# A change to a kernel

A Trainium2 kernel in raw Bass. Each change is traced through the code before it is run; then its result is given, and at the end why.

## The inputs

From the reference program:

~~~python
kernel_name = 'mk_adaln_d2_jaxref_r4_f7faf7'
~~~

The reference program's inputs, by name, type and shape:

~~~text
L0_attn_x: float32 [8, 512, 256]
L0_attn_Wqkv: float32 [768, 256]
L0_attn_Wproj: float32 [256, 256]
L0_attn_bproj: float32 [256]
L0_ffn_centroids: float32 [8, 256]
L0_ffn_ln_g: float32 [8, 256]
L0_ffn_ln_b: float32 [8, 256]
L0_ffn_w1: float32 [8, 1024, 256]
L0_ffn_b1: float32 [8, 1024]
L0_ffn_w2: float32 [8, 256, 1024]
L0_ffn_b2: float32 [8, 256]
L0_c: float32 [8, 256]
L0_wmod: float32 [256, 1536]
L1_attn_Wq: float32 [256, 256]
L1_attn_Wk: float32 [256, 256]
L1_attn_Wv: float32 [256, 256]
L1_attn_Wfc: float32 [256, 256]
L1_ffn_Wg: float32 [256, 8]
L1_ffn_W1: float32 [8, 256, 512]
L1_ffn_W2: float32 [8, 512, 256]
L1_c: float32 [8, 256]
L1_wmod: float32 [256, 1536]
~~~

## The kernel

This version passes the check below. Parts that the changes do not touch are left out, as marked.

~~~python
from contextlib import ExitStack
import numpy as np
import concourse.bass as bass
from concourse import mybir
ALU = mybir.AluOpType
ACT = mybir.ActivationFunctionType
AX = mybir.AxisListType
F32 = mybir.dt.float32
I32 = mybir.dt.int32
U32 = mybir.dt.uint32
P = 128
B, S, D = 8, 512, 256
T = B * S
NT = T // P
TB = S // P
C = D // P
H, HD = 16, 16
E = 8
F0, F1 = 1024, 512
NTILE = NT + E - 1
CAP = T // E
DEEP = 6
LN_EPS = 1e-5
ATT_EPS = 1e-6
PROB_BITS = 30
SA, CA, GA, SB_, CB, GB = range(6)
def constants():
    p = np.arange(P)
    ident = np.eye(P)
    before = (p[:, None] < p[None, :])
# ... lines 31 to 40 left out
N_CONST = 4 * P + E + E * NT + 2 * H + P + NTILE + NT + P
def two_layer_kernel(nc, a):
    ctx = ExitStack()
    with ctx:
        def sbuf(name, cols, dt=F32):
            return ctx.enter_context(nc.sbuf_tensor(name, [P, cols], dt))
        def sem(name):
            return ctx.enter_context(nc.semaphore(name))
        x = sbuf("x", NT * D)
        rows = sbuf("rows", NT * D)
        wlo = sbuf("wlo", 16384)
        whi = sbuf("whi", 16384)
        cst = sbuf("cst", N_CONST)
        vs = sbuf("vs", TB * C * (P + 1))
        key = sbuf("key", NT * E)
# ... lines 56 to 58 left out
        modT = sbuf("modT", 2 * 2 * C * B)
# ... lines 60 to 63 left out
        small = sbuf("small", 96)
        extra = sbuf("extra", 4 * P)
        proj_bias = sbuf("proj_bias", D + C * E)
        eps_t = sbuf("eps_t", 1)
        idx = [sbuf(f"idx{i}", 1, I32) for i in range(2)]
        psall = ctx.enter_context(nc.psum_tensor("psall", [P, 8 * 512], F32))
        ps = [psall[:, i * 512:(i + 1) * 512] for i in range(8)]
        x3 = x[:, :].rearrange("p (t d) -> p t d", d=D)
        rows3 = rows[:, :].rearrange("p (t d) -> p t d", d=D)
        key3 = key[:, :].rearrange("p (t e) -> p t e", e=E)
        modT4 = modT[:, :].rearrange("p (l j b) -> p l j b", l=2, b=B)
        vs4 = vs[:, :].rearrange("p (k c n) -> p k c n", k=TB, c=C)
        ident, before, ones, blocks = (cst[:, i * P:(i + 1) * P] for i in range(4))
# ... lines 77 to 85 left out
        class Carve:
            def __init__(self, region):
                self.region, self.at = region, 0
            def __call__(self, cols, dt=F32):
                ap = self.region[:, self.at:self.at + cols]
                self.at += cols
                assert self.at <= self.region.shape[1], self.at
                return ap if dt is F32 else ap.bitcast(dt)
# ... lines 94 to 100 stand in the diff
                self.eng, self.sem, self.base, self.n, self.off = eng, sem(name), 0, 0, 0
            def put(self, ins):
                ins.then_inc(self.sem, 1)
                self.n += 1
                return ins
            def sync(self):
                self.eng.wait_ge(self.sem, self.off + (self.base + self.n))
            def do(self, ins):
                self.put(ins)
                self.sync()
            def loop(self, i, per):
                self.base, self.n, self.off, self.per = self.base + self.n, 0, i * per, per
            def end(self, times):
                assert self.n == self.per, f"marks in the body: {self.n}, not {self.per}"
                self.base, self.n, self.off = self.base + self.n * times, 0, 0
        def settle(eng):
            eng.nop(nofuse=True)
        def bc_mid(ap, n):
# ... lines 119 to 189 stand in the diff
        wproj = cv(C * D).rearrange("p (c n) -> p c n", c=C)
        cent = proj_bias[:, D:D + C * E].rearrange("p (c e) -> p c e", c=C)
        bproj = proj_bias[:, 0:D]
# ... lines 193 to 207 left out
        stat_sets = [(st[:, :], mv[:, :], rstd[:, :])] + [
            (small[:, o:o + 6 * TB], small[:, o + 6 * TB:o + 8 * TB], small[:, o + 8 * TB:o + 9 * TB]) for o in (0, 9 * TB)]
        mod_rows4 = mod_d.rearrange("b (l j d) -> b l j d", l=2, d=D)
        def load_modbc(eng, parts):
            for n, (l, j) in enumerate(parts):
                eng.dma_start(modbc[:, :, n, :],
# ... lines 214 to 226 stand in the diff
                step(s)
                if ch:
                    ch.end(B - 2)
            step(B)
            step(B + 1)
        def wait_prev(eng, s, b, per=1):
            if not (isinstance(b, int) and b == 0):
                eng.wait_ge(s, b * per)
# ... lines 235 to 251 stand in the diff
                                  mod_rows4[:, l, GB, :].unsqueeze(1).broadcast_to([B, S, D])).then_inc(s_fin, 16)
                fin_b = fin_d[0][0:T, 0:2 * D].rearrange("(b k p) (h d) -> b h p k d", k=TB, p=P, h=2)
                for b in range(B):
                    eng.wait_ge(ev["n2"], b + 1)
                    eng.dma_start(fin_b[b, 0], rows3[:, b * TB:(b + 1) * TB, :]).then_inc(s_fin, 16)
                    eng.wait_ge(ev["gx"], b + 1)
                    eng.dma_start(fin_b[b, 1], x3[:, b * TB:(b + 1) * TB, :]).then_inc(s_fin, 16)
# ... lines 259 to 266 stand in the diff
                    return modbc[:, bass.ds(b, 1), j, :].broadcast_to([P, TB, D])
                def then(b, name, ins):
# ... lines 269 to 289 left out
                def norm_x(b):
                    wait_prev(eng, ev["nT"], b)
                    normalize(b, 1, [n3[:, k, :] for k in range(TB)], xk(b)).then_inc(ev["n"], 1)
                def phi_q(b):
                    eng.wait_ge(ev["eq"], b + 1)
# ... lines 295 to 298 left out
                def phi_k(b, tiles):
                    for k in tiles:
                        eng.wait_ge(ev["ek"], b * TB + (k + 1))
                        ch.do(eng.tensor_scalar(fk3[:, k, :], fk3[:, k, :], 1.0, None, ALU.min))
                        eng.scalar_tensor_tensor(fk3[:, k, :], ps[k % 2][:, 0:D], 0.0, fk3[:, k, :], ALU.max, ALU.add).then_inc(ev["phik"], 1)
# ... lines 304 to 310 left out
                def divide(b):
# ... lines 312 to 315 left out
                    for c in range(C):
                        last = eng.tensor_scalar(dens[:, c], att[:, c, :, P:PW], ATT_EPS, None, ALU.add)
                    ch.do(last)
                    ch.do(eng.reciprocal(den_sb, den_sb))
                    for c in range(C):
                        last = eng.tensor_tensor(out[:, c], att[:, c, :, 0:P].rearrange("p k (h d) -> p k h d", d=HD),
                                                 dens[:, c].unsqueeze(3).broadcast_to([P, TB, PH, HD]), ALU.mult)
# ... lines 323 to 329 stand in the diff
                    then(b, "pa", eng.tensor_tensor(h3, b_pr.rearrange("p (k d) -> p k d", d=D), bc_mid(bproj, TB), ALU.add))
                    ch.do(eng.tensor_tensor(h3, h3, mb(b, 0), ALU.mult))
                    xb = x3[:, bass.ds(b * TB, TB), :]
                    ch.do(eng.tensor_tensor(xb, xb, h3, ALU.add))
# ... lines 334 to 350 left out
                def norm_rows(b):
                    normalize(b, 3, [rows3[:, bass.ds(b * TB + k, 1), :].rearrange("p o d -> p (o d)") for k in range(TB)],
                              [h3[:, k, :] for k in range(TB)]).then_inc(ev["n2"], 1)
                def keep_scores(b):
# ... lines 355 to 365 stand in the diff
                    eng.wait_ge(ev["hTT"], b + 1)
                    eng.tensor_tensor(h3, h3, modbc[:, bass.ds(b, 1), 3, :].broadcast_to([P, TB, D]), ALU.mult).then_inc(ev["gh"], 1)
                    eng.wait_ge(ev["gh"], b + 1)
                    xb = x3[:, bass.ds(b * TB, TB), :]
                    eng.tensor_tensor(xb, xb, h3, ALU.add).then_inc(ev["gx"], 1)
                batch_pipeline(eng, [(2, add_h)])
            @block.scalar
# ... lines 373 to 378 stand in the diff
                        eng.wait_ge(ev[f"mv{which}"], b + 1)
                        var = mv_.rearrange("p (k s) -> p k s", s=2)[:, :, 1]
                        eng.activation(rs_, var, ACT.Ln, bias=eps_t[:, :]).then_inc(s_ln[which - 1], 1)
                        eng.wait_ge(s_ln[which - 1], b + 1)
                        eng.activation(rs_, rs_, ACT.Exp, scale=-0.5).then_inc(ev[f"rs{which}"], 1)
                    return stage
# ... lines 385 to 390 stand in the diff
                                              bias=modT4[:, 0, 2 * SA + c, bass.ds(b, 1)])
                    last.then_inc(ev["hT"], 1)
                def exp_q(b):
# ... lines 394 to 397 left out
                    last.then_inc(ev["eq"], 1)
                def keep_kv(tiles):
                    def stage(b):
                        for k in tiles:
                            eng.wait_ge(ev["kv"], b * TB + (k + 1))
                            if k == 0:
                                wait_prev(eng, ev["kvo"], b)
                                wait_prev(eng, ev["oT"], b)
                            eng.activation(vs4[:, k, :, 0:P], ps[k % 2][:, D:2 * D].rearrange("p (c n) -> p c n", c=C), ACT.Copy)
                            eng.activation(fk3[:, k, :], ps[k % 2][:, 0:D], ACT.Exp).then_inc(ev["ek"], 1)
                    return stage
                def copy_oT(b):
                    eng.wait_ge(ev["oT"], b + 1)
                    wait_prev(eng, ev["aff"], b)
                    for c in range(C):
                        last = eng.activation(oT[:, c, :], ps[6 + c][:, :], ACT.Copy)
                    last.then_inc(ev["oTc"], 1)
                def copy_hT(b):
                    eng.wait_ge(ev["hTT"], b + 1)
                    for c in range(C):
# ... lines 418 to 431 stand in the diff
                        for c in range(C):
                            last = eng.matmul(b_att[:, k, c * PW:(c + 1) * PW], fq3[:, c, k * P:(k + 1) * P], kvm[c], start=True, stop=True)
                    last.then_inc(ev["att"], 1)
                def turn(src, at, ready, done, freed, parts=1):
# ... lines 436 to 444 left out
                turn_n = turn(n3, 0, "n", "nT", lambda b: wait_prev(eng, ev["phik"], b, TB))
                turn_o = turn(fk3, 6, "o", "oT", lambda b: None)
                turn_h = turn(h3, 6, "h", "hTT", lambda b: eng.wait_ge(ev["oTc"], b + 1), 2)
# ... lines 448 to 453 stand in the diff
                    last.then_inc(ev["q"], 1)
                def kv_proj(b):
                    for k in range(TB):
                        if k >= 2:
                            eng.wait_ge(ev["phik"], b * TB + (k - 1))
                        for c in range(C):
# ... lines 460 to 465 stand in the diff
                        for k in range(TB):
                            last = eng.matmul(ps[2 + c][:, 0:P + 1], fk3[:, k, c * P:(c + 1) * P], vs4[:, k, c, :], start=k == 0, stop=k == TB - 1)
# ... lines 468 to 473 stand in the diff
                                              start=c == 0, stop=c == C - 1)
                    last.then_inc(ev["pr"], 1)
                def score(b):
                    eng.wait_ge(ev["hTc"], b + 1)
                    eng.wait_ge(ev["pa"], b + 1)
                    for k in range(TB):
                        for c in range(C):
                            last = eng.matmul(ps[4][:, k * E:(k + 1) * E], oT[:, c, k * P:(k + 1) * P], cent[:, c, :], start=c == 0, stop=c == C - 1)
                    last.then_inc(ev["aff"], 1)
                batch_pipeline(eng, [(2, attend), (1, turn_n), (2, turn_o), (1, q_proj), (2, project), (1, kv_proj), (1, kv_sum),
                          (2, turn_h), (2, score)])
        cv = Carve(vs)
        onehot, eqx, rank, tt = (cv(NT * E) for _ in range(4))
        cv = Carve(extra)
        incl, tmp = cv(NT * E), cv(NT * E)
        cmp = vs[:, NT * E:NT * E + (NTILE + 1) * E]
        cv = Carve(proj_bias)
        mx, amin, texp_f = cv(NT), cv(NT), cv(NTILE + 1)
# ... lines 492 to 497 left out
        cv = Carve(whi)
        NC = 3
        gtx, sel, keyE = (cv(NT * E) for _ in range(3))
        anyt, part, ngt, thr_bc = cv(NT), cv(E), cv(E), cv(P)
# ... lines 502 to 504 left out
        LOW_PART = 4
        def te(ap):
            return ap.rearrange("p (t e) -> p t e", e=E)
# ... lines 508 to 535 left out
        def invert_dve(eng, ch, layer):
# ... lines 537 to 540 left out
            eng.tensor_tensor(tile_hot, bc_last(base_f, NTILE), bc_mid(tile_at, NT), ALU.is_equal).then_inc(p_held, 1)
            eng.wait_ge(p_held, 3 * layer + 1)
            eng.tensor_tensor(held[:, :, 0:NTILE], tile_hot, bc_last(token_less_all, NTILE), ALU.mult).then_inc(p_held, 1)
            for n in range(0, NT, NT // LOW_PART):
                part = slice(n, n + NT // LOW_PART)
                eng.tensor_tensor(low_hot[:, part, :], bc_mid(count, NT // LOW_PART), bc_last(low_f[:, part], P), ALU.is_equal).then_inc(p_low, 1)
# ... lines 547 to 549 left out
        def invert_pool(eng, layer):
            eng.wait_ge(p_held, 3 * layer + 1)
            eng.tensor_tensor(held[:, :, NTILE:], tile_hot, bc_last(weight[:, :], NTILE), ALU.mult).then_inc(p_held, 1)
# ... lines 553 to 565 left out
        p_one, p_pre, p_exp, p_held, p_low, p_inv = (sem("p_" + n) for n in "one pre exp held low inv".split())
# ... lines 567 to 573 left out
        with nc.Block() as block:
            @block.sync
            def _(eng):
                eng.dma_start(whi[:, :], a["w2"]).then_inc(s_w2, 16)
                eng.dma_start(g0T, a["ln_gT"]).then_inc(s_bias, 16)
                eng.dma_start(be0T, a["ln_bT"]).then_inc(s_bias, 16)
                eng.dma_start(b1T, a["b1T"]).then_inc(s_bias, 16)
                eng.wait_ge(s_fin, 16 * (2 + 2 * B))
                eng.dma_start(b2bc, a["b2"].unsqueeze(0).broadcast_to([P, E, D])).then_inc(s_bias, 16)
            @block.vector
            def _(eng):
                ch = Chain(eng, "s_vp")
                choose(eng, ch).then_inc(p_one, 1)
                eng.wait_ge(p_exp, 1)
                ch.do(eng.tensor_scalar(weight[:, :], weight[:, :], 1.0, None, ALU.add))
                ch.do(eng.reciprocal(weight[:, :], weight[:, :]))
                eng.wait_ge(p_pre, 1)
                place(eng, ch)
                eng.wait_ge(s_fin, 16 * (2 + 2 * B))
                invert_dve(eng, ch, 0)
                eng.wait_ge(p_inv, 1)
                keep_tokens(eng, ch)
            @block.scalar
            def _(eng):
                eng.wait_ge(p_one, 1)
                eng.activation(weight[:, :], mx, ACT.Exp, scale=-1.0).then_inc(p_exp, 1)
            @block.tensor
            def _(eng):
                eng.wait_ge(p_one, 1)
                prefix_pe(eng, onehot).then_inc(p_pre, 1)
                hold_clock(eng, 32)
                invert_pe(eng, 0).then_inc(p_inv, 1)
            @block.gpsimd
            def _(eng):
                invert_pool(eng, 0)
        def wait_some(eng, s, count, each=1):
            if count > 0:
                eng.wait_ge(s, count * each)
        s_in = [sem(f"s_in{i}") for i in range(DEEP)]
        class Tile:
# ... lines 614 to 617 left out
            def after(self, n):
                return not self.static or self.j >= n
        def pipeline(eng, stages, head, count=NTILE):
            def step(i, at):
                for lag, stage in stages:
                    if not isinstance(i, int) or 0 <= at - lag < count:
                        stage(Tile(i, at - lag))
# ... lines 625 to 632 left out
        def expert_stage(tag, cv, cx, src_d, dst_d, rounds_before, w_up, w_down, nf, prep_in, hidden_act, bias_row, waits):
# ... lines 634 to 643 left out
            e_ = {n: sem(f"{tag}_{n}") for n in names.split()}
            s_st = [sem(f"{tag}_st{i}") for i in range(2)]
# ... lines 646 to 649 left out
            with nc.Block() as block:
                @block.sync
                def _(eng):
                    eng.wait_ge(e_["tin"], 3)
                    waits(eng, "sync")
                @block.gpsimd
                def _(eng):
                    def fetch_rows(j):
                        wait_some(eng, e_["sum"], j - DEEP + 1)
                        eng.indirect_dma_start(xin[j % DEEP], None, src_d, bass.IndirectOffsetOnAxis(tok_i[:, j:j + 1].bitcast(U32), 0),
                                               bounds_check=T, oob_is_err=False).then_inc(s_in[j % DEEP], 16)
                    def put_rows(j):
                        eng.wait_ge(e_["out" if normed else "sum"], j + 1)
                        eng.indirect_dma_start(dst_d, bass.IndirectOffsetOnAxis(tok_i[:, j:j + 1].bitcast(U32), 0), fout[j % 2], None,
                                               bounds_check=T - 1, oob_is_err=False).then_inc(s_st[j % 2], 16)
                    for s in range(NTILE + DEEP):
                        if s < NTILE:
                            fetch_rows(s)
                        if s >= DEEP:
                            put_rows(s - DEEP)
                    for par in range(2):
                        eng.wait_ge(s_st[par], 16 * ((NTILE + 1 - par) // 2))
# ... lines 672 to 706 left out
                def _(eng):
# ... lines 708 to 722 left out
                    def rstd(t):
                        _, mv_, rs_ = ln[t.par]
                        eng.wait_ge(e_["mv"], t.j + 1)
                        eng.activation(rs_, mv_[:, 1:2], ACT.Ln, bias=eps_t[:, :]).then_inc(e_["ln"], 1)
                        eng.wait_ge(e_["ln"], t.j + 1)
                        eng.activation(rs_, rs_, ACT.Exp, scale=-0.5).then_inc(e_["rs"], 1)
                    pipeline(eng, ([(3, rstd)] if normed else []) + [(0, act_in), (1, act_hidden)], head)
                @block.vector
                def _(eng):
# ... lines 732 to 764 left out
                    def norm_rows(t):
# ... lines 766 to 769 left out
        cv = Carve(rows)
        def waits0(eng, who):
            if who == "sync":
                eng.dma_start(wqkv1, a["wqkv1"]).then_inc(s_wa, 16)
                for k in range(TB):
                    eng.dma_start(wfc[k * 32:(k + 1) * 32].rearrange("r j n -> r (j n)"), a["wfc"]).then_inc(s_wa, 16)
                eng.dma_start(wg, a["wg"]).then_inc(s_wa, 16)
            elif who in ("vector", "scalar"):
                eng.wait_ge(s_bias, 64)
                if who == "vector":
                    eng.wait_ge(s_w1, 16)
            elif who == "down":
                eng.wait_ge(s_w2, 16)
        def prep0(eng, e, dst, bank):
            for c in range(C):
                last = eng.activation(dst[:, c * P:(c + 1) * P], bank[:, c * P:(c + 1) * P], ACT.Identity,
                                      scale=g0T[:, c, bass.ds(e, 1)], bias=be0T[:, c, bass.ds(e, 1)])
# ... lines 787 to 798 left out
        expert_stage("f0", cv, Carve(x), fin_d[0], nx_d, [0] * DEEP, wlo[:, :].rearrange("p (e c n) -> p e c n", e=E, c=C),
                     whi[:, :].rearrange("p (e f n) -> p e f n", e=E, n=D), F0 // P, prep0, relu0, bias0, waits0)
# ... lines 801 to 804 left out
        cv = Carve(whi)
# ... lines 806 to 832 left out
        def tile_steps(stages, project_steps=None):
# ... lines 834 to 840 left out
        c_ = {n: sem("c_" + n) for n in names.split()}
        s_n1 = [sem(f"s_n1{i}") for i in range(4)]
        s_hst = [sem(f"s_hst{i}") for i in range(2)]
        s_x1 = [sem(f"s_x1{i}") for i in range(2)]
        s_vst = [sem(f"s_vst{i}") for i in range(2)]
        s_vld = [sem(f"s_vld{i}") for i in range(2)]
        s_ks = [sem(f"s_ks{i}") for i in range(2)]
        s_m3 = [sem(f"s_m3{i}") for i in range(2)]
        s_ebz, s_vz = sem("s_ebz"), sem("s_vz")
        with nc.Block() as block:
            @block.sync
            def _(eng):
# ... lines 853 to 878 left out
                def load_x(t):
                    b = t // TB
                    if t % TB == 0:
                        eng.wait_ge(s_fin, 16 * (2 + 2 * B + done_by(t, LAG_XLD, LAG_H, 1)))
# ... lines 883 to 897 left out
            def _(eng):
                eng.memset(ebd[0], 0.0)
                eng.memset(ebd[1], 0.0).then_inc(s_ebz, 1)
                def mask_other(t):
                    eng.wait_ge(c_["comp"], t + 1)
                    s3 = sc[t % 3]
                    eng.tensor_tensor(s3, s3, bc_mid(pair_mask, GR), ALU.add).then_inc(c_["msk"], 1)
                def sub_max(t):
                    eng.wait_ge(c_["mx"], t + 1)
                    s3 = sc[t % 3]
                    eng.tensor_tensor(s3, s3, bc_last(mx1[t % 2], 32), ALU.subtract).then_inc(c_["sub"], 1)
                def normalize_exp(t):
                    eng.wait_ge(c_["sm"], t + 1)
                    s3 = sc[t % 3]
                    eng.tensor_tensor(s3, s3, bc_last(rs1[t % 2], 32), ALU.mult).then_inc(c_["mul"], 1)
                def add_attention(t):
                    b, k = t // TB, t % TB
                    eng.wait_ge(c_["ya"], b + 1)
                    eng.wait_ge(s_x1[b % 2], 16 * (b // 2 + 1))
                    eng.tensor_tensor(xr[b % 3][:, k, :], xr[b % 3][:, k, :], yb[:, k, :], ALU.add).then_inc(c_["xa"], 1)
                tile_steps([(LAG_ET, normalize_exp), (LAG_X, add_attention), (LAG_MX, mask_other), (LAG_MX, sub_max)])
            @block.vector
            def _(eng):
# ... lines 921 to 924 left out
                def max_scores(t):
                    eng.wait_ge(c_["msk"], t + 1)
                    eng.tensor_reduce(mx1[t % 2], sc[t % 3], AX.X, ALU.max).then_inc(c_["mx"], 1)
                def sum_exp(t):
                    eng.wait_ge(c_["ex"], t + 1)
                    ch.do(eng.tensor_reduce(rs1[t % 2], sc[t % 3], AX.X, ALU.add))
                    eng.reciprocal(rs1[t % 2], rs1[t % 2]).then_inc(c_["sm"], 1)
# ... lines 932 to 954 left out
                def norm2(t):
# ... lines 956 to 961 left out
                    eng.scalar_tensor_tensor(h1[t % 2], h1[t % 2], ln2[t % 2][2], m3[:, 2, :], ALU.mult, ALU.add).then_inc(c_["h"], 1)
# ... lines 963 to 965 left out
            def _(eng):
                s_l = sem("ca_l2")
                eng.preload_act_table_set("natural_log_exp_and_others")
                def rstd2(t):
# ... lines 970 to 972 left out
                    eng.activation(ln[2], ln[1][:, 1:2], ACT.Ln, bias=eps_t[:, :]).then_inc(s_l, 1)
                    eng.wait_ge(s_l, t + 1)
                    eng.activation(ln[2], ln[2], ACT.Exp, scale=-0.5).then_inc(c_["rs2"], 1)
                def shift_h(t):
# ... lines 977 to 980 left out
                    for c in range(C):
                        last = eng.activation(hT[b % 2][:, c, k * P:(k + 1) * P], b_T[:, c * P:(c + 1) * P], ACT.Identity,
                                              scale=modT4[:, 1, 2 * CA + c, b:b + 1], bias=modT4[:, 1, 2 * SA + c, b:b + 1])
                    last.then_inc(c_["hT"], 1)
                def keep_v(t):
                    eng.wait_ge(c_["v"], t + 1)
                    wait_some(eng, s_vst[t % 2], t // 2, 16)
                    eng.activation(vrow[t % 2], b_v, ACT.Copy).then_inc(c_["ve"], 1)
                def keep_qk(t):
# ... lines 990 to 992 left out
                    eng.activation(zqk[b % 2][:, :, 4 * i:4 * i + 4], b_qk[t % 2].rearrange("p (h t) -> p t h", h=4), ACT.Copy).then_inc(c_["qke"], 1)
# ... lines 994 to 1003 left out
                def exps(t):
                    eng.wait_ge(c_["sub"], t + 1)
                    eng.activation(sc[t % 3], sc[t % 3], ACT.Exp, scale=HD ** -0.5).then_inc(c_["ex"], 1)
                def keep_oT(t):
# ... lines 1008 to 1010 left out
                    eng.activation(oT[:, :, 32 * p:32 * p + 32], b_pv.rearrange("p (t j) -> p j t", j=HH), ACT.Copy).then_inc(c_["oT"], 1)
                def keep_h1T(t):
                    eng.wait_ge(c_["tH"], t + 1)
                    wait_some(eng, c_["lg"], t - 1)
                    eng.activation(h1T[t % 2], b_T, ACT.Copy).then_inc(c_["h1T"], 1)
                def keep_logits(t):
                    eng.wait_ge(c_["lg"], t + 1)
                    eng.activation(key3[:, t, :], b_lg, ACT.Copy).then_inc(c_["key"], 1)
                tile_steps([(LAG_MX, compact((0, 1), False)), (LAG_N, shift_h), (LAG_V, keep_v), (LAG_EX, exps), (LAG_H, keep_h1T),
                            (LAG_MX, compact((2, 3), True)), (LAG_QK, keep_qk), (LAG_PV, keep_oT), (LAG_H, keep_logits), (LAG_X, rstd2)],
                           [(LAG_MX, compact((0, 1, 2, 3), True)), (LAG_N, shift_h), (LAG_V, keep_v), (LAG_EX, exps), (LAG_QK, keep_qk),
# ... lines 1022 to 1028 stand in the diff
                    wait_some(eng, c_["key"], done_by(t, LAG_N, LAG_H, 1))
                    for c in range(C):
                        last = eng.transpose(b_T[:, c * P:(c + 1) * P], n1[t % 4][:, c * P:(c + 1) * P], ident)
# ... lines 1032 to 1060 left out
                def turn_h(t):
                    eng.wait_ge(c_["h"], t + 1)
                    wait_some(eng, c_["hT"], done_by(t, LAG_H, LAG_N))
                    wait_some(eng, c_["key"], t)
# ... lines 1065 to 1082 left out
                def logits(t):
                    eng.wait_ge(c_["h1T"], t + 1)
                    wait_some(eng, c_["key"], t)
# ... lines 1086 to 1098 left out
                                              zk[b % 2][at, tok, :].rearrange("p t h -> p (t h)"), start=True, stop=True)
                    last.then_inc(c_["ss"], 1)
# ... lines 1101 to 1108 stand in the diff
            @block.sync
            def _(eng):
                eng.dma_start(wlo[:, 0:8192], a["W1"]).then_inc(s_l1w, 16)
                eng.dma_start(wlo[:, 8192:16384], a["W2"]).then_inc(s_l1w, 16)
            @block.vector
# ... lines 1114 to 1127 stand in the diff
                    ch.do(eng.tensor_tensor(cand, now[:, 0:1].bitcast(I32).broadcast_to([P, NC]), step3, ALU.bitwise_or))
                    for n in range(NC):
                        last = eng.tensor_scalar(above[:, n, :], keyE, cand_f[:, n:n + 1], None, ALU.is_ge, ALU.add, accum_out=part3[:, n:n + 1])
                    last.then_inc(q_part, 1)
                    ch.put(eng.tensor_scalar(step3, step3, 2, None, ALU.logical_shift_right))
                    eng.wait_ge(q_cnt, i + 1)
                    ch.do(eng.scalar_tensor_tensor(now[:, 1:], ps[0][:, 0:NC], float(CAP), cand_f, ALU.is_ge, ALU.mult))
# ... lines 1135 to 1144 stand in the diff
                ch.do(eng.tensor_tensor(te(rank), te(rank), bc_mid(ngt, NT), ALU.is_lt))
                ch.do(eng.tensor_tensor(sel, sel, rank, ALU.mult))
                ch.do(eng.tensor_tensor(sel, sel, gtx, ALU.add))
                ch.do(eng.tensor_reduce(anyt, te(sel), AX.X, ALU.max))
                ch.do(eng.tensor_tensor(te(tmp), bc_last(anyt, E), te(sel), ALU.subtract))
# ... lines 1150 to 1154 left out
                eng.wait_ge(s_fin, 16 * (2 + 2 * B + NT))
# ... lines 1156 to 1158 left out
                eng.wait_ge(p_inv, 2)
# ... lines 1160 to 1183 stand in the diff
                hold_clock(eng, 32)
                invert_pe(eng, 1).then_inc(p_inv, 1)
            @block.gpsimd
            def _(eng):
                invert_pool(eng, 1)
# ... lines 1189 to 1195 left out
        expert_stage("f1", Carve(rows), Carve(x), fin_d[1], a["out"],
                     [(NTILE - slot + DEEP - 1) // DEEP for slot in range(DEEP)], wlo[:, 0:8192].rearrange("p (e c n) -> p e c n", e=E, c=C),
                     wlo[:, 8192:16384].rearrange("p (e f n) -> p e f n", e=E, n=D), F1 // P, prep1, gelu1, None, waits1)
def kernel(L0_attn_x, L0_attn_Wqkv, L0_attn_Wproj, L0_attn_bproj, L0_ffn_centroids, L0_ffn_ln_g, L0_ffn_ln_b,
# ... lines 1200 to 1207 left out
    def turned(w):
# ... lines 1209 to 1242 left out
~~~

## The check

Each version is built for the chip and then run in the instruction-level simulator with its race detector on. The run must end, and the outputs must be finite and agree with the reference within bounds. A version can fail by a data race, a semaphore race, a deadlock, NaN or inf, wrong values, a read of memory that it has not written, or a refusal by the build. The simulator fills memory that was never written with NaN and refuses most reads of bytes that still belong to an earlier tile.

## Change 1, to the kernel above

~~~diff
--- before.py
+++ after.py
@@ -94,7 +94,7 @@
         mod_d = nc.dram_tensor("mod_rows", [B, 2 * 6 * D], F32).ap()
         fin_d = [nc.dram_tensor(f"ffn_rows{l}", [T + 1, 3 * D], F32).ap() for l in range(2)]
         nx_d = nc.dram_tensor("attn_rows", [T, 2 * D], F32).ap()
-        s_x, s_cst, s_w1, s_w2, s_wa, s_modbc = (sem(n) for n in ("s_x", "s_cst", "s_w1", "s_w2", "s_wa", "s_modbc"))
+        s_x, s_cst, s_w1, s_w2, s_wa, s_wb, s_modbc = (sem(n) for n in ("s_x", "s_cst", "s_w1", "s_w2", "s_wa", "s_wb", "s_modbc"))
         s_zero, s_fin, s_l1w, s_bias = (sem(n) for n in ("s_zero", "s_fin", "s_l1w", "s_bias"))
         class Chain:
             def __init__(self, eng, name):
@@ -119,71 +119,56 @@
             return ap.unsqueeze(1).broadcast_to([ap.shape[0], n, ap.shape[1]])
         def bc_last(ap, n):
             return ap.unsqueeze(2).broadcast_to([ap.shape[0], ap.shape[1], n])
-        cv = Carve(whi)
+        cv = Carve(wlo)
         wmod = cv(2 * C * 6 * D).rearrange("p (l c n) -> p l c n", l=2, c=C)
         cT = cv(2 * C * B)
         sgm = cv(2 * C * B)
         mr = cv(2 * 6 * D)
         g_abs = cv(2 * D)
         g_sgn = cv(2 * D)
-        zeros = wlo[:, 0:3 * D]
+        zeros = cv(3 * D)
+        c4 = cT.rearrange("p (l c b) -> p l c b", l=2, c=C)
         mr3 = mr.rearrange("p (l j d) -> p l j d", l=2, d=D)
-        s_c, s_e, s_sc, s_mm, s_mr, s_md, s_z = (sem(n) for n in ("s_c", "s_e", "s_sc", "s_mm", "s_mr", "s_md", "s_z"))
-        with nc.Block() as block:
-            @block.sync
-            def _(eng):
-                eng.dma_start(cT, a["cT"]).then_inc(s_c, 16)
-                eng.dma_start(wmod, a["wmod"]).then_inc(s_c, 16)
-                eng.dma_start(cst[:, :], a["consts"]).then_inc(s_cst, 16)
-                eng.dma_start(x3, a["x"].rearrange("(t p) d -> p t d", p=P)).then_inc(s_x, 16)
-                eng.wait_ge(s_mr, 1)
-                eng.dma_start(mod_d.rearrange("b (l j d) -> b l j d", l=2, d=D)[:, :, GA:], mr3[0:B, :, GA:]).then_inc(s_md, 16)
-                eng.wait_ge(s_md, 16)
-            @block.scalar
-            def _(eng):
-                eng.wait_ge(s_c, 32)
-                eng.activation(sgm, cT, ACT.Exp, scale=-1.0).then_inc(s_e, 1)
-            @block.vector
-            def _(eng):
-                ch = Chain(eng, "s_v0")
-                eng.memset(zeros, 0.0).then_inc(s_z, 1)
-                ch.put(eng.memset(eps_t[:, :], LN_EPS))
-                ch.put(eng.memset(vs[:, :], 1.0))
-                eng.wait_ge(s_e, 1)
-                ch.do(eng.tensor_scalar(sgm, sgm, 1.0, None, ALU.add))
-                ch.do(eng.reciprocal(sgm, sgm))
-                eng.tensor_tensor(cT, cT, sgm, ALU.mult).then_inc(s_sc, 1)
-                eng.wait_ge(s_mm, 1)
-                for l in range(2):
-                    for n in range(2):
-                        ch.put(eng.tensor_copy(mr[0:B, (3 * l + 1 + n) * 512:(3 * l + 2 + n) * 512], ps[2 * l + n][0:B, :]))
-                ch.put(eng.tensor_copy(modT[:, :], ps[6][:, 0:4 * C * B]))
-                ch.sync()
-                ch.put(eng.tensor_scalar(mr3[0:B, :, CB, :], mr3[0:B, :, CB, :], 1.0, None, ALU.add))
-                ch.put(eng.tensor_scalar(modT4[:, :, 2 * CA:2 * CA + 2, :], modT4[:, :, 2 * CA:2 * CA + 2, :], 1.0, None, ALU.add))
-                ga3, gs3 = (g[0:B, :].rearrange("p (l d) -> p l d", l=2) for g in (g_abs, g_sgn))
-                for part in (GA, GB):
-                    g = mr3[0:B, :, part, :]
-                    ch.put(eng.tensor_scalar(gs3, g, 0.0, 2.0, ALU.is_ge, ALU.mult))
-                    ch.do(eng.scalar_tensor_tensor(ga3, g, -1.0, g, ALU.mult, ALU.max))
-                    ch.do(eng.tensor_scalar(ga3, ga3, 0.25, None, ALU.max))
-                    ch.do(eng.scalar_tensor_tensor(g, gs3, -1.0, ga3, ALU.add, ALU.mult))
-                eng.memset(small[:, 0:1], 0.0).then_inc(s_mr, 1)
-            @block.tensor
-            def _(eng):
-                eng.wait_ge(s_sc, 1)
-                c4 = cT.rearrange("p (l c b) -> p l c b", l=2, c=C)
-                for l in range(2):
-                    for n in range(2):
-                        for c in range(C):
-                            eng.matmul(ps[2 * l + n][0:B, :], c4[:, l, c, :], wmod[:, l, c, (n + 1) * 512:(n + 2) * 512],
-                                       start=c == 0, stop=c == C - 1)
-                    for j in range(2 * C):
-                        for c in range(C):
-                            last = eng.matmul(ps[6][:, (l * 2 * C + j) * B:(l * 2 * C + j + 1) * B],
-                                              wmod[:, l, c, j * P:(j + 1) * P], c4[:, l, c, :],
-                                              start=c == 0, stop=c == C - 1)
-                last.then_inc(s_mm, 1)
+        mod_l = mod_d.rearrange("b (l j d) -> b l j d", l=2, d=D)
+        s_c, s_wm, s_wm1, s_e, s_sc, s_z, s_x0 = (sem(n) for n in ("s_c", "s_wm", "s_wm1", "s_e", "s_sc", "s_z", "s_x0"))
+        s_mm, s_mt, s_mk, s_md = (sem(n) for n in ("s_mm", "s_mt", "s_mk", "s_md"))
+        s_mr = [sem(f"s_mr{l}") for l in range(2)]
+        b_cols = [ps[2][:, 0:2 * C * B], ps[4][:, 0:2 * C * B]]
+        b_rows = [[ps[4 + 2 * l + n][0:B, :] for n in range(2)] for l in range(2)]
+        def mod_cols_pe(eng, l):
+            for j in range(2 * C):
+                for c in range(C):
+                    last = eng.matmul(b_cols[l][:, j * B:(j + 1) * B], wmod[:, l, c, j * P:(j + 1) * P], c4[:, l, c, :],
+                                      start=c == 0, stop=c == C - 1)
+            last.then_inc(s_mm, 1)
+        def mod_rows_pe(eng, l):
+            for n in range(2):
+                for c in range(C):
+                    last = eng.matmul(b_rows[l][n], c4[:, l, c, :], wmod[:, l, c, (n + 1) * 512:(n + 2) * 512],
+                                      start=c == 0, stop=c == C - 1)
+            last.then_inc(s_mm, 1)
+        def keep_mod_rows(eng, l):
+            eng.wait_ge(s_mm, 2 * l + 2)
+            for n in range(2):
+                last = eng.activation(mr[0:B, (3 * l + 1 + n) * 512:(3 * l + 2 + n) * 512], b_rows[l][n], ACT.Copy)
+            last.then_inc(s_mk, 1)
+        def bound_gates(eng, ch, l):
+            eng.wait_ge(s_mk, l + 1)
+            ch.put(eng.tensor_scalar(mr3[0:B, l, CB, :], mr3[0:B, l, CB, :], 1.0, None, ALU.add))
+            ga, gs = (g[0:B, l * D:(l + 1) * D] for g in (g_abs, g_sgn))
+            for part in (GA, GB):
+                g = mr3[0:B, l, part, :]
+                ch.do(eng.tensor_scalar(gs, g, 0.0, 2.0, ALU.is_ge, ALU.mult))
+                ch.do(eng.tensor_scalar(gs, gs, -1.0, None, ALU.add))
+                ch.do(eng.tensor_tensor(ga, g, gs, ALU.mult))
+                ch.do(eng.tensor_scalar(ga, ga, 0.25, None, ALU.max))
+                ch.do(eng.tensor_tensor(g, gs, ga, ALU.mult))
+            eng.nop(nofuse=True).then_inc(s_mr[l], 1)
+        def keep_mod_cols(eng, l):
+            eng.wait_ge(s_mm, 2 * l + 1)
+            eng.tensor_copy(modT4[:, l, 0:2 * CA, :], b_cols[l][:, 0:2 * CA * B].rearrange("p (j b) -> p j b", b=B))
+            eng.tensor_scalar(modT4[:, l, 2 * CA:2 * CA + 2, :], b_cols[l][:, 2 * CA * B:].rearrange("p (j b) -> p j b", b=B),
+                              1.0, None, ALU.add).then_inc(s_mt, 1)
         cv = Carve(whi)
         modbc = cv(B * 4 * D).rearrange("p (b j d) -> p b j d", b=B, d=D)
         wqkv = cv(C * 3 * D).rearrange("p (c n) -> p c n", c=C)
@@ -214,13 +199,15 @@
                               mod_rows4[:, l, j, :].unsqueeze(0).broadcast_to([P, B, D])).then_inc(s_modbc, 16)
         names = "mv1 rs1 n nT hT q eq phiq kv ek phik kvo kvm att o oT oTc pr pa mv2 rs2 h mv3 rs3 n2 hTT hTc aff key gh gx"
         ev = {n: sem("a_" + n) for n in names.split()}
-        def batch_pipeline(eng, stages, ch=None, per=0):
+        def batch_pipeline(eng, stages, ch=None, per=0, after=()):
             def step(s):
                 for lag, stage in stages:
                     if not isinstance(s, int) or 0 <= s - lag < B:
                         stage(s - lag)
-            step(0)
-            step(1)
+            for s in range(2):
+                step(s)
+                for extra_stage in after[s:s + 1]:
+                    extra_stage()
             with eng.Fori(2, B) as s:
                 if ch:
                     ch.loop(s - 2, per)
@@ -235,17 +222,28 @@
         with nc.Block() as block:
             @block.sync
             def _(eng):
+                x_in = a["x"].rearrange("(t p) d -> p t d", p=P)
+                eng.dma_start(cT, a["cT"]).then_inc(s_c, 16)
+                eng.dma_start(wmod[:, 0], a["wmod"][:, 0]).then_inc(s_wm, 16)
+                eng.dma_start(x3[:, 0:TB, :], x_in[:, 0:TB, :]).then_inc(s_x0, 16)
+                eng.dma_start(cst[:, :], a["consts"]).then_inc(s_cst, 16)
                 eng.dma_start(wqkv, a["wqkv0"]).then_inc(s_wa, 16)
-                eng.dma_start(wproj, a["wproj0"]).then_inc(s_wa, 16)
-                eng.dma_start(cent, a["cent"]).then_inc(s_wa, 16)
-                eng.dma_start(bproj, a["bproj"].partition_broadcast(P)).then_inc(s_wa, 16)
-                load_modbc(eng, [(0, GA), (0, CB), (0, SB_), (0, GB)])
+                eng.dma_start(wmod[:, 1], a["wmod"][:, 1]).then_inc(s_wm1, 16)
+                eng.dma_start(x3[:, TB:NT, :], x_in[:, TB:NT, :]).then_inc(s_x, 16)
+                eng.dma_start(wproj, a["wproj0"]).then_inc(s_wb, 16)
+                eng.dma_start(cent, a["cent"]).then_inc(s_wb, 16)
+                eng.dma_start(bproj, a["bproj"].partition_broadcast(P)).then_inc(s_wb, 16)
                 eng.wait_ge(s_z, 1)
                 for l in range(2):
                     eng.dma_start(fin_d[l][T:T + 1, :], zeros[0:1, :]).then_inc(s_zero, 16)
+                for l in range(2):
+                    eng.wait_ge(s_mr[l], 1)
+                    eng.dma_start(mod_l[:, l, GA:, :], mr3[0:B, l, GA:, :]).then_inc(s_md, 16)
+                    eng.wait_ge(s_md, 16 * (l + 1))
+                    if l == 0:
+                        load_modbc(eng, [(0, GA), (0, CB), (0, SB_), (0, GB)])
                 eng.wait_ge(s_zero, 32)
                 eng.dma_start(wlo[:, :], a["w1"]).then_inc(s_w1, 16)
-                eng.wait_ge(s_wa, 64)
                 eng.wait_ge(s_modbc, 64)
                 for l in range(2):
                     eng.dma_start(fin_d[l][0:T, 2 * D:].rearrange("(b s) d -> b s d", s=S),
@@ -259,8 +257,14 @@
             @block.vector
             def _(eng):
                 ch = Chain(eng, "s_va")
-                eng.wait_ge(s_x, 16)
-                eng.wait_ge(s_cst, 16)
+                eng.memset(zeros, 0.0).then_inc(s_z, 1)
+                ch.put(eng.memset(eps_t[:, :], LN_EPS))
+                ch.put(eng.memset(vs[:, :], 1.0))
+                eng.wait_ge(s_e, 1)
+                ch.do(eng.tensor_scalar(sgm, sgm, 1.0, None, ALU.add))
+                ch.do(eng.reciprocal(sgm, sgm))
+                eng.tensor_tensor(cT, cT, sgm, ALU.mult).then_inc(s_sc, 1)
+                eng.wait_ge(s_x0, 16)
                 def xk(b):
                     return [x3[:, bass.ds(b * TB + k, 1), :].rearrange("p o d -> p (o d)") for k in range(TB)]
                 def mb(b, j):
@@ -323,7 +327,7 @@
                     last.then_inc(ev["o"], 1)
                 def add_attention(b):
                     eng.wait_ge(ev["pr"], b + 1)
-                    eng.wait_ge(s_wa, 64)
+                    eng.wait_ge(s_wb, 48)
                     eng.wait_ge(s_modbc, 64)
                     wait_prev(eng, ev["gx"], b)
                     wait_prev(eng, ev["hTT"], b)
@@ -355,11 +359,19 @@
                     eng.wait_ge(ev["aff"], b + 1)
                     settle(eng)
                     eng.tensor_copy(key3[:, bass.ds(b * TB, TB), :].rearrange("p k e -> p (k e)"), ps[4][:, 0:TB * E]).then_inc(ev["key"], 1)
+                def first_mods():
+                    keep_mod_cols(eng, 0)
+                    bound_gates(eng, ch, 0)
+                    eng.wait_ge(s_cst, 16)
+                    eng.wait_ge(s_x, 16)
+                def second_mods():
+                    keep_mod_cols(eng, 1)
                 batch_pipeline(eng, [(2, divide), (1, phi_q), (2, add_attention), (1, lambda b: phi_k(b, (0, 1))), (2, stats_sum),
                           (1, lambda b: phi_k(b, (2, 3))), (2, norm_h), (1, mask_kv), (0, stats_x), (2, keep_scores),
-                          (0, norm_x), (2, norm_rows)], ch, 14)
+                          (0, norm_x), (2, norm_rows)], ch, 14, [first_mods, second_mods])
             @block.gpsimd
             def _(eng):
+                bound_gates(eng, Chain(eng, "s_pa"), 1)
                 eng.wait_ge(s_modbc, 64)
                 def add_h(b):
                     eng.wait_ge(ev["n2"], b + 1)
@@ -373,6 +385,8 @@
             def _(eng):
                 eng.preload_act_table_set("natural_log_exp_and_others")
                 s_ln = [sem(f"a_ln{i}") for i in range(3)]
+                eng.wait_ge(s_c, 16)
+                eng.activation(sgm, cT, ACT.Exp, scale=-1.0).then_inc(s_e, 1)
                 def rstd_of(which):
                     _, mv_, rs_ = stat_sets[which - 1]
                     def stage(b):
@@ -385,6 +399,8 @@
                 def shift_h(b):
                     eng.wait_ge(ev["nT"], b + 1)
                     wait_prev(eng, ev["kv"], b, TB)
+                    if isinstance(b, int) and b == 0:
+                        eng.wait_ge(s_mt, 1)
                     settle(eng)
                     for c in range(C):
                         last = eng.activation(hT[:, c, :], ps[c][:, :], ACT.Identity, scale=modT4[:, 0, 2 * CA + c, bass.ds(b, 1)],
@@ -418,14 +434,26 @@
                         last = eng.activation(oT[:, c, :], ps[6 + c][:, :], ACT.Copy)
                     last.then_inc(ev["hTc"], 1)
                 batch_pipeline(eng, [(1, shift_h), (2, copy_oT), (1, exp_q), (1, keep_kv((0, 1))), (2, rstd_of(2)),
-                          (1, keep_kv((2, 3))), (2, copy_hT), (2, rstd_of(3)), (0, rstd_of(1))])
+                          (1, keep_kv((2, 3))), (2, copy_hT), (2, rstd_of(3)), (0, rstd_of(1))],
+                               after=[lambda: keep_mod_rows(eng, 0), lambda: keep_mod_rows(eng, 1)])
             @block.tensor
             def _(eng):
+                eng.wait_ge(s_sc, 1)
+                eng.wait_ge(s_wm, 16)
+                mod_cols_pe(eng, 0)
+                mod_rows_pe(eng, 0)
                 eng.wait_ge(s_cst, 16)
-                eng.wait_ge(s_wa, 64)
+                def second_mods():
+                    eng.wait_ge(s_wm1, 16)
+                    eng.wait_ge(s_mk, 1)
+                    mod_cols_pe(eng, 1)
+                    mod_rows_pe(eng, 1)
                 def attend(b):
                     eng.wait_ge(ev["kvm"], b + 1)
                     eng.wait_ge(ev["phiq"], b + 1)
+                    if isinstance(b, int) and b == 0:
+                        eng.wait_ge(s_mt, 2)
+                        eng.wait_ge(s_mk, 2)
                     wait_prev(eng, ev["key"], b)
                     wait_prev(eng, ev["hTc"], b)
                     for k in range(TB):
@@ -448,6 +476,7 @@
                 def q_proj(b):
                     eng.wait_ge(ev["hT"], b + 1)
                     wait_prev(eng, ev["kvm"], b)
+                    eng.wait_ge(s_wa, 16)
                     for j in range(C):
                         for c in range(C):
                             last = eng.matmul(ps[2 + j][:, :], wqkv[:, c, j * P:(j + 1) * P], hT[:, c, :], start=c == 0, stop=c == C - 1)
@@ -460,6 +489,8 @@
                             last = eng.matmul(ps[k % 2][:, :], hT[:, c, k * P:(k + 1) * P], wqkv[:, c, D:3 * D], start=c == 0, stop=c == C - 1)
                         last.then_inc(ev["kv"], 1)
                 def kv_sum(b):
+                    if isinstance(b, int) and b == 0:
+                        second_mods()
                     eng.wait_ge(ev["phiq"], b + 1)
                     eng.wait_ge(ev["phik"], b * TB + TB)
                     for c in range(C):
@@ -468,6 +499,7 @@
                     last.then_inc(ev["kvo"], 1)
                 def project(b):
                     eng.wait_ge(ev["oTc"], b + 1)
+                    eng.wait_ge(s_wb, 48)
                     for k in range(TB):
                         for c in range(C):
                             last = eng.matmul(b_pr[:, k * D:(k + 1) * D], oT[:, c, k * P:(k + 1) * P], wproj[:, c, :],
@@ -1022,7 +1054,7 @@
                             (LAG_X, rstd2), (LAG_H, keep_h1T), (LAG_PV, keep_oT), (LAG_H, keep_logits)])
             @block.tensor
             def _(eng):
-                eng.wait_ge(s_wa, 64 + 16 * (2 + TB))
+                eng.wait_ge(s_wa, 16 + 16 * (2 + TB))
                 def turn_n(t):
                     eng.wait_ge(s_n1[t % 4], 16 * (t // 4 + 1))
                     wait_some(eng, c_["hT"], t)
@@ -1101,8 +1133,8 @@
                 tile_steps([(LAG_N, turn_n), (LAG_V, values), (LAG_QK, queries_keys), (LAG_H, turn_h), (LAG_PV, weigh), (LAG_H, logits), (LAG_S, scores)],
                            [(LAG_N, turn_n), (LAG_V, values), (LAG_QK, queries_keys), (LAG_Y, project), (LAG_H, turn_h), (LAG_PV, weigh),
                             (LAG_H, logits), (LAG_S, scores)])
-        q_sub, q_exp, q_norm, q_turn, q_keyE, q_part, q_cnt, q_thr, q_bc, q_gt, q_eq, q_pe = (
-            sem("q_" + n) for n in "sub exp norm turn keyE part cnt thr bc gt eq pe".split())
+        q_key, q_exp, q_turned, q_keyE, q_part, q_cnt, q_thr, q_mark, q_pe = (
+            sem("q_" + n) for n in "key exp turned keyE part cnt thr mark pe".split())
         cand_f = cand.bitcast(F32)
         thr_e = ps[3][:, 2 * P:2 * P + E]
         with nc.Block() as block:
@@ -1114,14 +1146,14 @@
             def _(eng):
                 ch = Chain(eng, "s_vq")
                 ch.do(eng.tensor_reduce(mx, key3, AX.X, ALU.max))
-                eng.tensor_tensor(key3, key3, bc_last(mx, E), ALU.subtract).then_inc(q_sub, 1)
+                eng.tensor_tensor(key3, key3, bc_last(mx, E), ALU.subtract).then_inc(q_key, 1)
                 for n in range(NC):
                     ch.put(eng.memset(step3[:, n:n + 1], (n + 1) << (PROB_BITS - 2)))
                 ch.put(eng.memset(best[0][:, 0:1], 0.0))
                 eng.wait_ge(q_exp, 1)
                 ch.do(eng.tensor_reduce(mx, key3, AX.X, ALU.add))
                 ch.do(eng.reciprocal(mx, mx))
-                eng.tensor_tensor(key3, key3, bc_last(mx, E), ALU.mult).then_inc(q_norm, 1)
+                eng.tensor_tensor(key3, key3, bc_last(mx, E), ALU.mult).then_inc(q_key, 1)
                 eng.wait_ge(q_keyE, 1)
                 for i in range(PROB_BITS // 2):
                     now, new = best[i % 2], best[1 - i % 2]
@@ -1135,10 +1167,10 @@
                     ch.do(eng.tensor_reduce(new[:, 0:1], now, AX.X, ALU.max))
                 thr = best[PROB_BITS // 2 % 2][:, 0:1]
                 eng.tensor_copy(thr_bc, thr.broadcast_to([P, P])).then_inc(q_thr, 1)
-                eng.wait_ge(q_bc, 1)
-                eng.tensor_tensor(te(sel), key3, bc_mid(thr_e, NT), ALU.is_equal).then_inc(q_eq, 1)
+                eng.wait_ge(q_turned, 2)
+                eng.tensor_tensor(te(sel), key3, bc_mid(thr_e, NT), ALU.is_equal).then_inc(q_mark, 1)
                 ch.do(eng.tensor_tensor(te(gtx), key3, bc_mid(thr_e, NT), ALU.is_gt))
-                eng.tensor_reduce(part, te(gtx).rearrange("p t e -> p e t"), AX.X, ALU.add).then_inc(q_gt, 1)
+                eng.tensor_reduce(part, te(gtx).rearrange("p t e -> p e t"), AX.X, ALU.add).then_inc(q_mark, 1)
                 eng.wait_ge(q_pe, 1)
                 ch.do(eng.tensor_scalar(ngt, ps[2][:, 0:E], -1.0, float(CAP), ALU.mult, ALU.add))
                 prefix_dve(eng, ch)
@@ -1160,24 +1192,24 @@
                 keep_tokens(eng, ch)
             @block.scalar
             def _(eng):
-                eng.wait_ge(q_sub, 1)
+                eng.wait_ge(q_key, 1)
                 eng.activation(key[:, :], key[:, :], ACT.Exp).then_inc(q_exp, 1)
-                eng.wait_ge(q_turn, 1)
+                eng.wait_ge(q_turned, 1)
                 eng.activation(keyE, ps[3][:, 0:2 * P], ACT.Copy).then_inc(q_keyE, 1)
             @block.tensor
             def _(eng):
-                eng.wait_ge(q_norm, 1)
+                eng.wait_ge(q_key, 2)
                 for c in range(2):
                     last = eng.transpose(ps[3][:, c * P:(c + 1) * P], key[:, c * P:(c + 1) * P], ident)
-                last.then_inc(q_turn, 1)
+                last.then_inc(q_turned, 1)
                 for i in range(PROB_BITS // 2):
                     eng.wait_ge(q_part, i + 1)
                     eng.matmul(ps[0][:, 0:NC], same_e, part3, start=True, stop=True).then_inc(q_cnt, 1)
                 eng.wait_ge(q_thr, 1)
-                eng.transpose(ps[3][:, 2 * P:3 * P], thr_bc, ident).then_inc(q_bc, 1)
-                eng.wait_ge(q_eq, 1)
+                eng.transpose(ps[3][:, 2 * P:3 * P], thr_bc, ident).then_inc(q_turned, 1)
+                eng.wait_ge(q_mark, 1)
                 prefix_pe(eng, sel)
-                eng.wait_ge(q_gt, 1)
+                eng.wait_ge(q_mark, 2)
                 eng.matmul(ps[2][:, 0:E], ones, part, start=True, stop=True).then_inc(q_pe, 1)
                 eng.wait_ge(p_one, 2)
                 prefix_pe(eng, onehot).then_inc(p_pre, 1)
~~~

### Trace

1. Hunks in order.
 - Semaphore `s_wb` is added.
 - The modulation carve moves from `whi` to `wlo`, with `zeros` inside it. The separate block goes, replaced by `mod_cols_pe`, `mod_rows_pe`, `keep_mod_rows`, `bound_gates` and `keep_mod_cols` on banks 2 and 4 to 7, with `s_mm, s_mt, s_mk, s_mr, s_md`.
 - `batch_pipeline` gains `after`.
 - Sync: split loads on `s_c, s_wm, s_wm1, s_x0, s_x, s_wa, s_wb`.
 - Vector: memsets, sigmoid, `first_mods`, `second_mods`; `add_attention` waits `s_wb`.
 - Pool: `bound_gates(…, 1)`.
 - Scalar: the exp, an `s_mt` wait in `shift_h`, two `keep_mod_rows`.
 - Tensor: layer-0 matmuls, `second_mods` inside `kv_sum`, new waits in `attend`, `q_proj`, `project`.
 - Next block: the `s_wa` constant becomes 16 + 16·(2+TB).
 - Router: the `q_` semaphores are merged into `q_key, q_turned, q_mark`.

2. Space in `wlo`: 6144 + 32 + 32 + 3072 + 512 + 512 + 768 = 11072 columns of 16384, so the carve fits. Does `w1` overwrite live bytes there? Sync waits `s_md` 32 and `s_zero` 32 first. `s_md` 32 follows `s_mr[1]`, which follows pool's last op, `s_mk` 2, `s_mm` 4, and so every matmul on `wmod` and `cT`. For layer 0, `s_mr[0]` follows vector's last write of `g_abs`. The region is dead by then.

3. Sigmoid start: scalar waits `s_c` 16 and raises `s_e`; vector waits `s_e`, and its first `ch.do` covers the `eps_t` and `vs` memsets too. `cT` is multiplied and `s_sc` raised. PE waits `s_sc` and `s_wm` 16. Only `wmod[:, 0]` is read before `s_wm1`. Each of these reads has its writer's semaphore.

4. Gate rows: `mr` columns 512 to 1535 for l=0 are j = 2 to 5, exactly what `mr3[0:B, l, GA:, :]` sends out. The `s_mr` increment sits on a `nop`, which the Trainium skill's PSUM page says is not a completion signal. Here the preceding `ch.do` has waited for count base+n, which includes the earlier `CB` put, so all writes are complete before the nop issues. Pool has its own chain `s_pa`, so its rewrites are waited on as well, and all its operands are SBUF.

5. Loads of x: vector's step 0 reads `x3[:, 0:TB]` after `s_x0`. `first_mods` waits `s_x` and `s_cst` before step 1. Pool reaches x3 through `n2`, raised by vector later still. `add_attention` and `project` wait `s_wb` 48, all three increments; `q_proj` waits `s_wa` 16, its one increment. In the next block `s_wa` totals 16 + 16 + 16·TB + 16, equal to the new constant. Waits on `s_wa` in omitted lines, if any, cannot be judged.

6. Cycle check. Vector step 0 needs `rs1` from scalar step 0, which has no new wait beyond `s_c`. Scalar then waits `s_mm` 2, from PE's prelude. Vector `first_mods` needs `s_mm` 1 and `s_mk` 1. PE's `second_mods` needs `s_mk` 1 and a DMA already issued before sync's first wait. Scalar's second `keep_mod_rows` needs `s_mm` 4. No engine waits on itself through another; no deadlock shows.

7. Bank 2: `b_cols[0]` is `ps[2][:, 0:32]`. Could `q_proj(0)` overwrite it before vector copies it? `q_proj(0)` waits `hT` 1; `shift_h(0)` runs with b = 0 at step(1), where s is a Python integer, so `if isinstance(b, int) and b == 0` holds and it waits `s_mt` 1. The copy therefore precedes q_proj.

8. Bank 4, first reuse: `b_rows[0]` occupies banks 4 and 5. `second_mods` on PE is emitted by `kv_sum(0)`, lag 1, also at integer step 1. It waits `s_mk` 1, so scalar has read banks 4 and 5 before `mod_cols_pe(1)` writes bank 4. `mod_rows_pe(1)` writes banks 6 and 7.

9. Who then reads banks 4, 6 and 7 of layer 1? Vector reads bank 4 in `keep_mod_cols(eng, 1)`, run by `second_mods` after its whole step(1): after `mask_kv(0)`, `stats_x(1)` and `norm_x(1)`. Scalar reads banks 6 and 7 in `keep_mod_rows(eng, 1)`, after its whole step(1).

10. The next PE user is `attend(0)`, listed as `(2, attend)`. Its guard is `if isinstance(b, int) and b == 0:` with `s_mt` 2 and `s_mk` 2. Which step produces b = 0? step(0) gives -2 and step(1) gives -1, both rejected by `0 <= s - lag < B`. b = 0 occurs at s = 2, inside `with eng.Fori(2, B) as s`. There `s` is a loop register value, not an int: `step` itself tests `not isinstance(s, int)` for this case. The later integer steps are B and B+1, giving b = 6 and 7. So the guard is true on no call, and neither wait is emitted.

11. Does any other wait order it? `attend` waits `kvm` ≥ 1, `phiq` ≥ 1, and `wait_prev` on `key` and `hTc`, which with symbolic b waits for b, i.e. 0 on the first trip. `phiq` is raised in vector's step(1), and `kvm`, whose line is left out, belongs to `mask_kv`; both precede vector's `second_mods`. Nothing waits on scalar's second `keep_mod_rows`.

12. Does `b_att` cover those banks? Its definition is left out. `attend` waits for `key`, whose reader takes `ps[4]`, and for `hTc`, whose reader takes `ps[6 + c]`; these are its release waits. Four k slots of 2·PW columns, with PW above P, exceed 256 each, so four banks are needed: 4 to 7 fits. The intended `s_mt` 2 and `s_mk` 2 waits name the same banks.

13. On the clock: after `kvm` reaches 1, PE's next stage is `attend(0)`, while vector still has stats and normalization of batch 1 (with a round trip to scalar for `rs1`) before it reads bank 4. The PE write is unordered against that read and likely lands first. The later damage would be wrong modT for layer 1, met after the race.

14. Router: `q_key` is vector only, values 1 then 2 with `q_exp` between; `q_turned` is PE only, 1 then 2; `q_mark` is vector only, 1 then 2. Each wait has one meaning in the order of its single writer.

15. Weighing: space, loads, DRAM rows and merged semaphores close. The first fault is `attend(0)` writing banks 4 to 7 unordered with `keep_mod_cols(1)` and `keep_mod_rows(1)`, because its guard cannot fire in the Fori body. A data race is forecast; wrong values would come second.

Verdict before the run: it fails with a data race (chance of passing: 6 in 100).

### Result

The version failed with a data race.

~~~text
PsumBankConflict: PSUM bank conflict (core 0): Activation READ(psall) and the earlier PE WRITE(psall) both use PSUM bank 6, partitions 0-31, and nothing orders them: the earlier instruction is PE instruction #58 and engine Activation is only synchronized with PE instructions through #52.
Prior Instruction I-952 :  PE Matmult out=[dt.float32@psall_set+3208:[[4096, 128], [1, 136]]] in=[dt.float32@extra_set+136:[[512, 128], [1, 136]], dt.float32@whi_set+13056:[[16384, 128], [1, 128]]] start_tensor_calc=True stop_tensor_calc=True tile_size=(128, 128) tile_position=(0, 0) 
Current Instruction I-728 : ACT Activation wait:S[s_mm]>=4 out=[dt.float32@wlo_set+8256:[[16384, 8], [1, 512]]] in=[dt.float32@psall_set+3072:[[4096, 8], [1, 512]], 0, 1, 0] func=ActivationFunctionType.Copy 
~~~

## Trying a fix

Steps 10 and 11 found it: the PE Matmult I-952, reading `extra` and `whi`, is `attend(0)` in the `Fori` body. It writes bank 6 unordered with Activation I-728, `keep_mod_rows(eng, 1)` at `s_mm` 4. The two waits must be emitted whenever `attend` is traced.

~~~diff
--- before.py
+++ after.py
@@ -452,7 +452,6 @@
                     eng.wait_ge(ev["kvm"], b + 1)
                     eng.wait_ge(ev["phiq"], b + 1)
-                    if isinstance(b, int) and b == 0:
-                        eng.wait_ge(s_mt, 2)
-                        eng.wait_ge(s_mk, 2)
+                    eng.wait_ge(s_mt, 2)
+                    eng.wait_ge(s_mk, 2)
                     wait_prev(eng, ev["key"], b)
                     wait_prev(eng, ev["hTc"], b)
~~~

PE now waits for both layer-1 evacuations before `attend` writes banks 4 to 7. Both reads need only step-1 work and the four `s_mm` marks PE has already issued, so no cycle arises; later trips find the counts at 2. The guards in `shift_h` and `kv_sum` have lag 1 and fire. A fault hidden until now, such as layer 1's row store beside the `modbc` loads, remains possible, but those address disjoint columns. A pass is likely. Chance of passing: 83 in 100.

The patched version passed the check.

The run confirms that the unconditional waits order `attend` after both layer-1 readers; the patched version was not run on a chip. The patch cures the fault and keeps the change's other parts. "must be emitted whenever `attend` is traced" is too strong: the waits are needed once, before the first trip. The patched lines repeat them on all six loop trips and at both later steps, where they are already satisfied.

## Why change 1 failed

A Python guard is decided when the code is traced, so it cannot pick out the first trip of `Fori`. A bank may be overwritten only when every read of its old data is ordered before the write; here nothing on PE ordered `attend(0)` after the two layer-1 reads. In the original kernel a separate Block held the modulation work, before the batch block. On a chip, by the Trainium skill's PSUM page, simultaneous access gives an error and wrong data; an early write destroys unread rows (not run).

The trace in hindsight. Step 10 decided it, with steps 8, 9 and 11 supplying the unordered banks. Step 11 is wrong to say that nothing waits on scalar's second `keep_mod_rows`: Pool's `bound_gates(eng, Chain(eng, "s_pa"), 1)` waits `s_mk` 2, as step 2 itself says. No wait on PE before `attend(0)` follows from it, so the conclusion stands. Recounted: the carve is 11072 columns, `s_wa` reaches 16 + 16·(2+TB), and the later integer steps give b = 6 and 7. Step 11 rested on the left-out `mask_kv`, and step 12 inferred `b_att`'s banks because its definition is left out; the message settles that bank 6 is among them, with PW = 136. Step 9 also named vector's read of bank 4 in `keep_mod_cols(eng, 1)`; the run stopped on bank 6, so that pair was not reported. The patched version closes it too, through `s_mt` 2. The wrong `modT` that step 13 expects later was not observed.

To carry over. When a once-only wait is guarded by `isinstance(b, int) and b == 0` in a lagged pipeline, compute the step at which that stage's b is 0 and check that this step is unrolled, not inside the runtime loop. Here lag 1 met the guard and lag 2 did not.
